# A change to a kernel

A Trainium2 kernel in raw Bass. Each change is traced through the code before it is run; then its result is given, and at the end why.

## The inputs

From the reference program:

~~~python
kernel_name = 'mk_metaformer_d4_conv_nhwc768_r4_90e6b5'
~~~

The reference program's inputs, by name, type and shape:

~~~text
x: float32 [1, 16, 16, 192]
L0_conv_wq: float32 [12, 16, 192]
L0_conv_bq: float32 [12, 16]
L0_conv_wk: float32 [12, 16, 192]
L0_conv_bk: float32 [12, 16]
L0_conv_wv: float32 [12, 16, 192]
L0_conv_bv: float32 [12, 16]
L0_conv_rel_pos_h: float32 [31, 16]
L0_conv_rel_pos_w: float32 [31, 16]
L0_conv_proj_w: float32 [192, 192]
L0_conv_proj_b: float32 [192]
L0_ffn_Wg: float32 [192, 8]
L0_ffn_W1: float32 [8, 192, 768]
L0_ffn_b1: float32 [8, 768]
L0_ffn_W2: float32 [8, 768, 192]
L0_ffn_b2: float32 [8, 192]
L1_conv_qkv_w: float32 [192, 576]
L1_conv_qkv_b: float32 [576]
L1_conv_proj_w: float32 [192, 192]
L1_conv_proj_b: float32 [192]
L1_conv_rel_pos_h: float32 [63, 16]
L1_conv_rel_pos_w: float32 [63, 16]
L1_ffn_Wr: float32 [192, 8]
L1_ffn_br: float32 [8]
L1_ffn_Wfc: float32 [8, 192, 768]
L1_ffn_bfc: float32 [8, 768]
L1_ffn_Wproj: float32 [8, 768, 192]
L1_ffn_bproj: float32 [8, 192]
L2_conv_qkv_w: float32 [192, 576]
L2_conv_qkv_b: float32 [576]
L2_conv_proj_w: float32 [192, 192]
L2_conv_proj_b: float32 [192]
L2_conv_rel_pos_h: float32 [63, 16]
L2_conv_rel_pos_w: float32 [63, 16]
L2_ffn_ln1_w: float32 [192]
L2_ffn_ln2_w: float32 [192]
L2_ffn_c_attn_w: float32 [576, 192]
L2_ffn_c_proj_w: float32 [192, 192]
L2_ffn_w_g: float32 [8, 192]
L2_ffn_c_fc: float32 [8, 192, 768]
L2_ffn_c_proj_e: float32 [8, 768, 192]
L3_conv_gate_w: float32 [8, 192]
L3_conv_w1: float32 [8, 768, 192]
L3_conv_b1: float32 [8, 768]
L3_conv_w2: float32 [8, 192, 768]
L3_conv_b2: float32 [8, 192]
L3_conv_ws1: float32 [768, 192]
L3_conv_bs1: float32 [768]
L3_conv_ws2: float32 [192, 768]
L3_conv_bs2: float32 [192]
L3_ffn_Wg_s: float32 [1, 192, 384]
L3_ffn_Wu_s: float32 [1, 192, 384]
L3_ffn_Wd_s: float32 [1, 384, 192]
L3_ffn_Wg_r: float32 [8, 192, 384]
L3_ffn_Wu_r: float32 [8, 192, 384]
L3_ffn_Wd_r: float32 [8, 384, 192]
L3_ffn_W_router: float32 [192, 8]
L3_ffn_expert_bias: float32 [8]
~~~

## The kernel

This version passes the check below. Parts that the changes do not touch are left out, as marked.

~~~python
from contextlib import ExitStack
import concourse.bass as bass
from concourse import mybir
F32 = mybir.dt.float32
F32R = mybir.dt.float32r
U32 = mybir.dt.uint32
ALU = mybir.AluOpType
ACT = mybir.ActivationFunctionType
AX = mybir.AxisListType
P = 128
SIDE = 16
T = SIDE * SIDE
TT = T // P
C = 192
KC = 2
CH = C // KC
CR = C - P
NH = 12
HD = C // NH
SLOT = 64
PAIRS = NH // 2
GROUPS = NH // 4
REL = 2 * SIDE - 1
RELS = 2 * REL
RELW = RELS * NH
RELH = RELW // KC
E = 8
# ... lines 28 to 32 left out
CONST = {}
_at = 0
for _name, _n in (("ident", P), ("earlier", P), ("ones", P), ("iota", E), ("onehot", TT * 2 * SIDE), ("rowhot", TT * SIDE), ("places", 64),
# ... lines 36 to 39 left out
ATTN = (dict(rel=True, eps=1e-6), dict(rel=True, eps=1e-6), dict(rel=True, eps=1e-6), dict(rel=False, eps=1e-5))
# ... lines 41 to 47 left out
BASE = [sum(m["n"] for m in MOE[:i] if not m["cap"]) for i in range(len(MOE) + 1)]
# ... lines 49 to 52 left out
BLOCKS = (("attn", 0), ("moe", 0), ("attn", 1), ("moe", 1), ("attn", 2), ("attn", 3), ("moe", 2), ("moe", 3), ("moe", 4))
LN_WEIGHT = {("attn", 3): 0, ("moe", 2): 1}
def metaformer_kernel(nc, a, out):
    ctx = ExitStack()
    with ctx:
        def sb(name, shape, dt=F32):
            return ctx.enter_context(nc.sbuf_tensor(name, shape, dt))
        def sem(name):
            return ctx.enter_context(nc.semaphore(name))
        x = sb("x", [P, TT, C])
        tln = sb("tln", [P, TT, C])
        xb = sb("xb", [P, TT, C])
# ... lines 65 to 70 left out
        xT = sb("xT", [P, KC, T])
        consts = sb("consts", [P, CONST_W])
        ident = consts[:, CONST["ident"]]
        wqkv = sb("wqkv", [CH, 4, KC, 3 * C])
        wproj = sb("wproj", [P, 4, GROUPS, C])
        bqkv = sb("bqkv", [P, 3, 3 * C])
        bproj = sb("bproj", [P, 3, C])
        bq4 = sb("bq4", [P, 3, C])
        bq_col = sb("bq_col", [CH, 3, KC])
        reltab = sb("reltab", [CH, 3, RELH])
        qTs = sb("qTs", [CH, KC, T])
        relall = sb("relall", [P, TT, RELS, NH])
        rel = sb("rel", [P, TT, 2, SIDE, NH])
        q_st = sb("q_st", [P, TT, NH, SLOT])
        k_st = sb("k_st", [P, TT, NH, SLOT])
        v_st = sb("v_st", [P, TT, NH, 32])
        qT = sb("qT", [P, PAIRS, T])
        kT = sb("kT", [P, PAIRS, T])
# ... lines 89 to 98 left out
        w1 = [sb(f"w1_{s}", [P, KC * 768]) for s in range(4)]
        w2 = [sb(f"w2_{s}", [P, 2 * HB * C]) for s in range(4)]
        w1 += [wqkv[:, :, :, :].rearrange("p i c n -> p (i c n)")[:, k * KC * 768:(k + 1) * KC * 768] for k in range(2)]
        w2 += [wproj[:, :, :, :].rearrange("p i g n -> p (i g n)")[:, 0:2 * HB * C],
               bqkv[:, :, :].rearrange("p i n -> p (i n)")[:, 0:2 * HB * C]]
        w1 += [kT[:, :, :].rearrange("p a t -> p (a t)"), hid[:, :, :].rearrange("p c t -> p (c t)")]
        w2 += [qT[:, :, :].rearrange("p a t -> p (a t)")[:, 0:2 * HB * C],
               relall[:, :, :, :].rearrange("p t r n -> p (t r n)")[:, 0:2 * HB * C]]
        wr = sb("wr", [P, 5, KC, E])
# ... lines 108 to 110 left out
        lnw = sb("lnw", [CH, 2, KC])
        w1_hi, w1_lo = sb("w1_hi", [P, KC, 768], F32R), sb("w1_lo", [P, KC, 768], F32R)
        xT_hi, xT_lo = sb("xT_hi", [P, KC, T], F32R), sb("xT_lo", [P, T], F32R)
# ... lines 114 to 122 left out
        first = sb("first", [P, TT, E])
# ... lines 124 to 130 left out
        disp = probs[:, 0].rearrange("p h t k -> p h (t k)")
        comb = probs[:, 1].rearrange("p h t k -> p h (t k)")
        combT = pT[:, 0].rearrange("p t h k -> p (t h) k")
        xdT = pT[0:CH, 1].rearrange("p t h k -> p t (h k)")
# ... lines 135 to 142 stand in the diff
        B_XD, B_HP, B_HT, B_YP, B_SUM = (0, 1), ((0, 1), (2, 3)), (5, 6), 7, 4
        x_in, ident_in, c_in, wqkv0_in = sem("x_in"), sem("identity_in"), sem("consts_in"), sem("first_wqkv_in")
        aw_in = [sem(f"attn_weights_in{i}") for i in range(4)]
        mw_in = [sem(f"moe_small_in{i}") for i in range(5)]
        w1_in = [sem(f"expert_w1_in{s}") for s in range(8)]
        w2_in = [sem(f"expert_w2_in{s}") for s in range(8)]
        rel_out = [sem(f"rel_to_dram{t}") for t in range(TT)]
        rel_in = [sem(f"rel_from_dram{t}") for t in range(TT)]
# ... lines 151 to 153 left out
        kst_ready = sem("k_onehots_ready")
        var_ready, rstd_ready, xn_ready = sem("var_ready"), sem("rstd_ready"), sem("xn_ready")
        xT_psum, xT_act, xT_dve = sem("xT_psum"), sem("xT_act"), sem("xT_dve")
        qTs_psum, qTs_ready = sem("qTs_psum"), sem("qTs_ready")
# ... lines 158 to 163 stand in the diff
        qT_psum, qT_dve, qT_act = sem("qT_psum"), sem("qT_dve"), sem("qT_act")
        s_psum, nmax_ready, exp_ready = sem("scores_psum"), sem("nmax_ready"), sem("exp_ready")
        rinv_ready, p_ready, p_ready_dve = sem("rinv_ready"), sem("probs_ready"), sem("probs_ready_dve")
        pT_psum, pT_dve, pT_act = sem("pT_psum"), sem("pT_dve"), sem("pT_act")
# ... lines 168 to 186 left out
        def w1_cols(w, b):
            w = w[:, :] if len(w.shape) == 2 else w[:, :, :].rearrange("p k n -> p (k n)")
            return w.rearrange("p (k n) -> p k n", k=KC)[:, :, b * 2 * P:(b + 1) * 2 * P]
        def ln_bank(t, rows):
            return bank[B_LN[t]][0:rows, 0:KC * P].rearrange("p (k n) -> p k n", k=KC)
        def keys_of(n, t):
            return (t + 1) * P if n == 3 else T
        def scores_bank(p, h):
            return bank[B_S[p % 2][h]][:, :].rearrange("p (t k) -> p t k", t=TT)
        def head_rows(h):
            return slice(h * SLOT, (h + 1) * SLOT)
        def kT_copies(n, by_act):
            return 3 + (2 if by_act else 1) * n
# ... lines 200 to 203 left out
        def rel_ap(i, t, along):
            step_h, step_w = SIDE * RELW, RELW
            if along == 0:
                first_at, step_h = t * (SIDE // TT) * NH, step_h + NH
            else:
                first_at, step_w = REL * NH, step_w + NH
            return bass.AP(scratch.tensor, i * T * RELW + t * P * RELW + first_at,
# ... lines 211 to 218 stand in the diff
            row = head * SLOT + HD + SIDE
            return kT[row:row + SIDE, 3 * (i // 2):3 * (i // 2) + 3, (i % 2) * P:(i % 2 + 1) * P]
        block = ctx.enter_context(nc.Block())
        @block.sync
        def _(sp):
            def load_expert(m, j, i):
                e = 2 * j + i
                s = e if m == 2 else (i + SHIFT[m]) % 2
                first = isinstance(j, int) and j == 0
                last = 2 * j + BASE[m] + i - 1
                two_slots = s < 2 and not (first and m in (0, 3))
                if s in (4, 5):
                    sp.wait_ge(qk_psum, 3 * TT)
                elif s in (6, 7):
                    sp.wait_ge(s_psum, len(ATTN) * PAIRS * TT)
                elif m == 3 and first:
                    sp.wait_ge(yp_psum, 1)
                elif two_slots:
                    sp.wait_ge(w1_lo_ready, 3 * last)
                n2 = a[f"M{m}_w2"].shape[2]
                sp.dma_start(w1[s][0:a[f"M{m}_w1"].shape[1], :], a[f"M{m}_w1"][bass.ds(e, 1)].rearrange("a p n -> (a p) n"))\
                    .then_inc(w1_in[s], 16)
                if two_slots:
                    sp.wait_ge(y_psum, 2 * last)
                sp.dma_start(w2[s][:, 0:n2], a[f"M{m}_w2"][bass.ds(e, 1)].rearrange("a p n -> (a p) n"))\
                    .then_inc(w2_in[s], 16)
            def load_attn(i):
                if i:
                    sp.dma_start(wqkv[:, i], a[f"A{i}_wqkv"]).then_inc(aw_in[i], 16)
                if ATTN[i]["rel"]:
                    sp.dma_start(bq_col[:, i], a[f"A{i}_bq"]).then_inc(aw_in[i], 16)
                    sp.dma_start(reltab[:, i], a[f"A{i}_reltab"]).then_inc(aw_in[i], 16)
                    sp.dma_start(bqkv[:, i], a[f"A{i}_bqkv"].partition_broadcast(P)).then_inc(aw_in[i], 16)
                    sp.dma_start(bproj[:, i], a[f"A{i}_bproj"].partition_broadcast(P)).then_inc(aw_in[i], 16)
                sp.dma_start(wproj[:, i], a[f"A{i}_wproj"]).then_inc(aw_in[i], 16)
            def load_small(m):
                sp.dma_start(wr[0:a[f"M{m}_wr"].shape[0], m], a[f"M{m}_wr"]).then_inc(mw_in[m], 16)
                if MOE[m]["rbias"]:
                    for t in range(TT):
                        sp.dma_start(rbias[:, m // 4, t], a[f"M{m}_rbias"].partition_broadcast(P)).then_inc(mw_in[m], 16)
                if MOE[m]["b"]:
                    n = MOE[m]["n"]
                    k = (0, 1, None, 2)[m]
                    sp.dma_start(b1[:, k, 0:n * 2 * HB], a[f"M{m}_b1"]).then_inc(mw_in[m], 16)
                    sp.dma_start(b2[0:n, k], a[f"M{m}_b2"]).then_inc(mw_in[m], 16)
            sp.dma_start(x[:, :, :], a["x"].rearrange("(t p) c -> p t c", p=P)).then_inc(x_in, 16)
            sp.dma_start(ident, a["consts"][:, CONST["ident"]]).then_inc(ident_in, 16)
            sp.dma_start(wqkv[:, 0], a["A0_wqkv"]).then_inc(wqkv0_in, 16)
            load_attn(0)
            sp.dma_start(consts[:, P:], a["consts"][:, P:]).then_inc(c_in, 16)
            load_small(0)
            for kind, n in BLOCKS:
                if kind == "attn":
                    if ATTN[n]["rel"]:
                        for t in range(TT):
                            sp.wait_ge(rel_dve, TT * n + t + 1)
                            sp.wait_ge(rel_act, TT * n + t + 1)
                            offsets = sides(n) * REL
                            sp.dma_start(scratch[n, t * P:(t + 1) * P, 0:offsets * NH],
# ... lines 278 to 284 stand in the diff
                        for i in range(2):
                            load_expert(n, 0, i)
                        load_attn(n + 1)
                        load_small(n + 1)
                    elif n == 2:
# ... lines 290 to 292 left out
                        sp.dma_start(lnw[:, :, :], a["lnw"]).then_inc(mw_in[2], 16)
                        for e in range(6):
                            load_expert(2, e // 2, e % 2)
                else:
# ... lines 297 to 303 left out
                    with sp.Fori(1, E // 2) as j:
# ... lines 305 to 308 left out
            for t in range(TT):
                sp.wait_ge(acc_done, 2 * (BASE[-1] - 1) + t + 1)
                sp.dma_start(out[t * P:(t + 1) * P, :], x[:, t, :]).then_inc(y_out, 16)
            sp.wait_ge(y_out, 16 * TT)
        @block.gpsimd
        def _(pool):
# ... lines 315 to 318 left out
            pool.memset(q_st[:, :, :, :], 0.0).then_inc(pool_ready, 1)
# ... lines 320 to 324 left out
            pool.memset(kT[:, :, :], 0.0).then_inc(pool_ready, 1)
# ... lines 326 to 328 left out
            for t in range(TT):
                at = CONST["onehot"].start + t * 2 * SIDE
                oh = consts[:, at:at + 2 * SIDE].unsqueeze(1).broadcast_to([P, NH, 2 * SIDE])
                pool.tensor_copy(k_st[:, t, :, HD:HD + 2 * SIDE], oh).then_inc(kst_ready, 1)
                at = CONST["rowhot"].start + t * SIDE
# ... lines 334 to 341 stand in the diff
                    for h in range(1 if p == 0 else 0, 2):
                        pool.wait_ge(rinv_ready, 2 * g + h + 1)
                        pr = probs[:, p % 2, h]
# ... lines 345 to 364 left out
            for kind, n in BLOCKS:
                if kind == "attn":
# ... lines 367 to 372 left out
                    attn(n)
# ... lines 374 to 394 left out
        def _(act):
            def x_transposed(k, weight):
                kind, n = BLOCKS[k]
                split_too = kind == "moe" and not MOE[n]["cap"]
                rows = P if split_too else CH
                for t in range(TT if split_too else 0):
                    act.wait_ge(xT_psum, TT * k + t + 1)
                    act.activation(xT_hi[:, :, t * P:(t + 1) * P], ln_bank(t, P), ACT.Copy).then_inc(xT_hi_ready, 1)
# ... lines 403 to 405 left out
                for c in range(KC if weight is not None else 0):
                    act.wait_ge(mw_in[2], 32)
                    ins = act.activation(xT[0:CH, c, 0:P], ln_bank(0, CH)[:, c], ACT.Copy, scale=lnw[:, weight, c:c + 1])
                if weight is None:
                    ins = act.activation(xT[0:rows, :, 0:P], ln_bank(0, rows), ACT.Copy)
                ins.then_inc(xT_act, 1)
            def attn(n):
                if ATTN[n]["rel"]:
                    for t in range(TT):
                        act.wait_ge(rel_psum, 4 * n + 2 * t + 2)
                        offsets = sides(n) * REL
# ... lines 417 to 437 stand in the diff
                        for t in range(TT):
                            act.activation(probs[:, p % 2, h, t, 0:keys_of(n, t)], scores_bank(p, h)[:, t, 0:keys_of(n, t)], ACT.Exp,
                                           bias=nmax[:, p % 2, h, t:t + 1],
                                           accum_out=rsum[:, p % 2, h, t:t + 1]).then_inc(exp_ready, 1)
                def outputs(g):
                    act.wait_ge(o_psum, n * GROUPS + g + 1)
                    act.activation(oT[:, g, :], bank[B_O[g]][:, 0:T], ACT.Copy).then_inc(o_ready, 1)
                exps(0)
                exps(1)
                for p in range(PAIRS):
                    act.wait_ge(pT_psum, n * PAIRS + p + 1)
                    act.activation(pT[:, p % 3, 0].rearrange("p h t -> p (h t)"), bank[B_PT[0]][:, :], ACT.Copy).then_inc(pT_act, 1)
                    if p + 2 < PAIRS:
# ... lines 451 to 454 left out
            def split(m, j, i, b):
# ... lines 456 to 458 left out
                act.activation(w1_cols(w1_hi, b), w1_cols(w1[s], b), ACT.Copy).then_inc(w1_hi_ready, 1)
            def places():
                act.wait_ge(xd_psum, 1)
                act.activation(xdT[:, 0], bank[B_XD[0]][0:CH, :], ACT.Copy, scale=lnw[:, 1, 0:1]).then_inc(xd_act, 1)
# ... lines 463 to 471 left out
                act.activation(combT[:, 2:4, :].rearrange("p a t -> p (a t)"), bank[B_HT[1]][:, :], ACT.Copy).then_inc(combT_act, 1)
                for ep in range(EP):
                    act.wait_ge(hpT_psum, 2 * ep + 1)
                    act.activation(hplaceT[:, 0:384], bank[B_HT[0]][:, 0:384], ACT.Copy).then_inc(hpT_act, 1)
                    if ep + 1 < EP:
                        gelu(ep + 1)
            def moe(m, k):
# ... lines 479 to 485 left out
                def expert(j, i, last=False):
                    g = BASE[m] + i
                    for b in range(HB):
# ... lines 489 to 491 left out
                        elif not cfg["b"]:
# ... lines 493 to 501 left out
                        if not cfg["split2"] and not last:
                            split(m, j + i, 1 - i, b)
                    for b in range(HB if cfg["split2"] and not last else 0):
# ... lines 505 to 511 left out
                if cfg["b"]:
                    kb = (0, 1, None, 2)[m]
                    act.wait_ge(gT_psum, kb + 1)
                    act.activation(gT[0:cfg["n"], :], bank[B_R][0:cfg["n"], T:2 * T], ACT.Copy).then_inc(gT_ready, 1)
# ... lines 516 to 518 left out
                if cfg["n"] > E:
                    expert(E // 2, 0, last=True)
                else:
                    expert(E // 2 - 1, 0)
                    expert(E // 2 - 1, 1, last=True)
            k = 0
            for kind, n in BLOCKS:
# ... lines 526 to 529 left out
                if kind == "attn":
                    attn(n)
                else:
                    moe(n, k)
                k += 1
        @block.tensor
# ... lines 536 to 542 stand in the diff
                    pe.wait_ge(xn_ready, 2 * n + t + 1)
                    for c in range(KC):
                        ins = pe.transpose(bank[B_LN[t]][0:wide, c * P:(c + 1) * P], xn[:, t, c * wide:(c + 1) * wide], ident)
                    ins.then_inc(xT_psum, 1)
                stay_warm(2 if BLOCKS[k][0] == "moe" else 1)
            def stay_warm(times, b=B_WARM):
                for _ in range(times):
                    pe.matmul(bank[b][:, 0:T], warm[:, 0:P], warm[:, :], start=True, stop=True)
            def attn(n, k):
                if n == 0:
                    pe.wait_ge(wqkv0_in, 16)
                else:
                    pe.wait_ge(aw_in[n], 96 if ATTN[n]["rel"] else 32)
                pe.wait_ge(xT_act, k + 1)
                pe.wait_ge(xT_dve, k + 1)
                if ATTN[n]["rel"]:
                    for h in range(KC):
                        for c in range(KC):
                            ins = pe.matmul(bank[B_QT0[h]][0:CH, 0:T], wqkv[:, n, c, h * CH:(h + 1) * CH],
                                            xT[0:CH, c, :], start=(c == 0), stop=(c == KC - 1))
                        ins.then_inc(qTs_psum, 1)
# ... lines 564 to 593 stand in the diff
                            tokens = qTs[:, half, :].rearrange("p (h w) -> p w h", w=SIDE)[:, kh, :]
                            offsets = reltab[:, 0, (REL + SIDE - 1 - kh) * NH // 2:(REL + 2 * SIDE - 1 - kh) * NH // 2]\
                                .rearrange("p (r a h) -> p h r a", r=SIDE, h=2)
                            for head in range(2):
                                row = head * SLOT + HD + SIDE
                                at = (kh - key_rows[0]) * SIDE
# ... lines 600 to 605 stand in the diff
                for b in range(3):
                    if b == 1:
                        pe.wait_ge(q_ready, TT * (n + 1))
                    for p in range(2):
                        for t in range(TT):
                            h = 2 * (2 * b + p)
# ... lines 612 to 642 stand in the diff
                                            kT[head_rows(h), p, 0:keys_of(n, t)], start=True, stop=True)
                            if t == TT - 1:
                                ins.then_inc(s_psum, 1)
                def project(g):
# ... lines 647 to 654 left out
                def probs_transposed(p):
                    if p:
                        pe.wait_ge(pT_act, n * PAIRS + p)
                        pe.wait_ge(pT_dve, n * PAIRS + p)
                    for h in range(2):
                        if p == 0 and h == 0:
                            pe.wait_ge(p_ready_dve, n + 1)
                        else:
                            pe.wait_ge(p_ready, (2 * PAIRS - 1) * n + 2 * p + h)
                        for t in range(TT):
                            for kt in range(keys_of(n, t) // P):
                                ins = pe.transpose(bank[B_PT[kt]][:, h * T + t * P:h * T + (t + 1) * P],
# ... lines 667 to 672 stand in the diff
                        pe.wait_ge(o_ready, GROUPS * n + 1)
                    for kt in range(TT):
                        first_q = kt * P if n == 3 else 0
                        for head in range(4):
                            ins = pe.matmul(bank[B_O[g]][32 * head:32 * (head + 1), first_q:T], v_st[:, kt, 4 * g + head, :],
# ... lines 678 to 690 stand in the diff
                        scores(p + 2)
                    probs_transposed(p)
                    if p % 2 == 0:
                        values_summed(p // 2 - 1)
                    if p == PAIRS - 2:
                        project(0)
                    if p == PAIRS - 1:
# ... lines 698 to 700 left out
            def places():
                stay_warm(5)
# ... lines 703 to 708 left out
                stay_warm(2)
                for t in range(TT):
                    pe.wait_ge(disp_ready, t + 1)
                    for c in range(KC):
                        ins = pe.matmul(bank[B_XD[c]][0:CH, :], xn[:, t, c * CH:(c + 1) * CH], disp[:, t],
                                        start=(t == 0), stop=(t == TT - 1))
                ins.then_inc(xd_psum, 1)
                def up(ep):
# ... lines 717 to 721 left out
                    for b in range(2):
                        for c in range(KC):
                            for ab in range(2):
                                e = 2 * ep + ab
                                ins = pe.matmul(bank[B_HP[ep % 2][b]][ab * CAP:(ab + 1) * CAP, 0:384],
                                                xdT[:, c, e * CAP:(e + 1) * CAP],
                                                w1[e][0:CH, c * 768 + b * 384:c * 768 + (b + 1) * 384],
                                                start=(c == 0), stop=(c == KC - 1))
                        ins.then_inc(hp_psum, 1)
                def add(ep):
# ... lines 732 to 745 left out
                for b in range(2):
                    for p in range(2):
                        for t in range(TT):
                            ep = 2 * b + p
                            ins = pe.transpose(bank[B_HT[b]][:, p * T + t * P:p * T + (t + 1) * P],
                                               comb[:, t, ep * P:(ep + 1) * P], ident)
                    ins.then_inc(combT_psum, 1)
                for ep in range(EP):
                    if ep + 1 < EP:
                        up(ep + 1)
                    for b in range(2):
# ... lines 757 to 761 left out
                        for c in range(HB):
                            ins = pe.transpose(bank[B_HT[b]][:, c * P:(c + 1) * P],
                                               hplace[:, (b * HB + c) * P:(b * HB + c + 1) * P], ident)
                        ins.then_inc(hpT_psum, 1)
                    if ep:
                        add(ep - 1)
# ... lines 768 to 778 left out
                add(EP - 1)
            def moe(m, k):
                cfg = MOE[m]
                pe.wait_ge(mw_in[m], {0: 48, 1: 80, 2: 32, 3: 48, 4: 48}[m])
                def router():
                    pe.wait_ge(xT_act, k + 1)
                    pe.wait_ge(xT_dve, k + 1)
                    for t in range(TT):
                        for c in range(KC):
                            rows = CH if cfg["cap"] else (P, CR)[c]
                            ins = pe.matmul(bank[B_R][:, t * E:(t + 1) * E], xT[0:rows, c, t * P:(t + 1) * P],
                                            wr[0:rows, m, c, :], start=(c == 0), stop=(c == KC - 1))
                    ins.then_inc(r_psum, 1)
                def expert(j, i, last=False):
# ... lines 793 to 848 left out
                    together = SC // 2 if last else SC
# ... lines 850 to 853 left out
                    for t in range(TT if last and not glu else 0):
# ... lines 855 to 864 left out
                if cfg["b"]:
                    pe.wait_ge(gates_ready, m + 1)
                    for t in range(TT):
                        ins = pe.transpose(bank[B_R][0:n, T + t * P:T + (t + 1) * P], gates[:, t, 0:n], ident)
# ... lines 869 to 879 left out
                for e in range(2 * looped(m), n):
                    expert(e // 2, e % 2, last=e == n - 1)
            pe.wait_ge(warm_ready, 1)
            nln = 0
            for k, (kind, n) in enumerate(BLOCKS):
                if (kind, n) == ("attn", 3):
# ... lines 886 to 888 left out
                (attn if kind == "attn" else moe)(n, k)
        @block.vector
        def _(dve):
            own = [0]
            def then(ins):
                own[0] += 1
                ins.then_inc(dve_own, 1)
            def settle():
                dve.wait_ge(dve_own, own[0])
            def ln(n, src, eps, dst=xn, twice=False, m=None, src_at=None, first=0):
                for t in range(first, TT):
                    if src_at is not None:
                        dve.wait_ge(dve_own, src_at[t])
                    then(dve.bn_stats(stats[:, t, :], src[:, t, :]))
                settle()
                for t in range(TT):
                    then(dve.bn_aggr(moments[:, t, :], stats[:, t, :]))
                settle()
                dve.tensor_scalar(var_eps[:, :], moments[:, :, 1], eps, None, ALU.add).then_inc(var_ready, 1)
# ... lines 908 to 910 left out
                for t in range(TT):
                    ins = dve.tensor_scalar(dst[:, t, 0:C], src[:, t, :], moments[:, t, 0:1], rstd[:, t:t + 1],
                                            ALU.subtract, ALU.mult)
                    if twice:
                        ins = dve.tensor_scalar(dst[:, t, C:], src[:, t, P:], moments[:, t, 0:1], rstd[:, t:t + 1],
                                                ALU.subtract, ALU.mult)
                    ins.then_inc(xn_ready, 1)
            def x_transposed(k, weight):
                kind, n = BLOCKS[k]
                split_too = kind == "moe" and not MOE[n]["cap"]
                rows = P if split_too else CH
# ... lines 922 to 928 left out
                for c in range(KC if weight is not None else 0):
                    dve.wait_ge(mw_in[2], 32)
                    ins = dve.tensor_scalar(xT[0:CH, c, P:T], ln_bank(1, CH)[:, c], lnw[:, weight, c:c + 1], None, ALU.mult)
                if weight is None:
                    ins = dve.tensor_copy(xT[0:rows, :, P:T], ln_bank(1, rows))
                ins.then_inc(xT_dve, 1)
            def attn(n):
                src = tln if n == 3 else x
                scale = float(HD) ** -0.5
                heads = "p (h d) -> p h d"
                if ATTN[n]["rel"]:
                    dve.wait_ge(aw_in[n], 96 if n else 80)
                    then(dve.tensor_scalar(bq4[:, n, :], bqkv[:, n, 0:C], scale, None, ALU.mult))
                    for h in range(KC):
                        dve.wait_ge(qTs_psum, KC * n + h + 1)
                        dve.tensor_scalar(qTs[:, h, :], bank[B_QT0[h]][0:CH, 0:T], bq_col[:, n, h:h + 1], None, ALU.add)\
                            .then_inc(qTs_ready, 1)
# ... lines 946 to 969 stand in the diff
                        ins = dve.tensor_tensor(k_st[:, t, :, 0:HD], kp, bqkv[:, n, C:2 * C].rearrange(heads, h=NH), ALU.add)
# ... lines 971 to 977 stand in the diff
                                                       ALU.mult, ALU.add)
# ... lines 979 to 1006 stand in the diff
                        if n == 3:
                            mask = consts[:, CONST["causal"]].unsqueeze(1).broadcast_to([P, TT, P])
                            own_keys = bank[B_S[p % 2][h]][:, 0:TT * (T - P) + TT * P].rearrange("p (a k) -> p a k", k=P)[:, 0:4:3]
                            then(dve.tensor_tensor(own_keys, own_keys, mask, ALU.add))
# ... lines 1011 to 1017 left out
                def recip(p, h):
                    dve.wait_ge(exp_ready, 4 * (n * PAIRS + p) + 2 * (h + 1))
# ... lines 1020 to 1023 left out
                dve.wait_ge(rinv_ready, 2 * n * PAIRS + 1)
# ... lines 1025 to 1028 left out
                for p in range(PAIRS):
                    for h in range(2):
                        if p and p + 2 < PAIRS:
                            row_max(p + 2, h)
                        if p + 1 < PAIRS:
                            recip(p + 1, h)
                    dve.wait_ge(pT_psum, n * PAIRS + p + 1)
# ... lines 1036 to 1042 left out
                for t in range(TT):
                    dve.wait_ge(proj_psum, TT * n + t + 1)
                    then(dve.tensor_tensor((tln if n == 3 else x)[:, t], bank[B_PROJ[t]][:, 0:C], (tln if n == 3 else xb)[:, t], ALU.add))
# ... lines 1046 to 1052 left out
            def moe(m):
# ... lines 1054 to 1057 left out
                if cfg["rbias"]:
                    dve.wait_ge(mw_in[m], {1: 80, 4: 48}[m])
                    then(dve.tensor_tensor(logits[:, :, :], lp, rbias[:, m // 4], ALU.add))
                else:
                    then(dve.tensor_copy(logits[:, :, :], lp))
                settle()
                for t in range(TT):
                    then(dve.max(top8[:, t, :], logits[:, t, :]))
                settle()
                dve.tensor_scalar(nmax_l[:, :], top8[:, :, 0], -1.0, None, ALU.mult).then_inc(negm_ready, 1)
                for t in range(TT):
                    then(dve.max_index(top_i[:, t, :], top8[:, t, :], logits[:, t, :]))
                settle()
                then(dve.tensor_copy(top_f[:, :, :], top_i[:, :, 0:2]))
                settle()
                for t in range(TT):
                    then(dve.tensor_scalar(first[:, t, :], iota, top_f[:, t, 0:1], None, ALU.is_equal))
                settle()
                for t in range(TT):
                    ins = dve.scalar_tensor_tensor(sel[:, t, :], iota, top_f[:, t, 1:2], first[:, t, :], ALU.is_equal, ALU.add)
                    if cfg["cap"] and t:
                        ins.then_inc(sel_ready, 1)
                    else:
                        then(ins)
# ... lines 1082 to 1084 left out
                if cfg["cap"]:
                    dve.wait_ge(pos_psum, 1)
                    then(dve.scalar_tensor_tensor(place[:, :, :], bank[B_R][:, 64:64 + TT * E].rearrange("p (t e) -> p t e", t=TT),
                                                  1.0, sel[:, :, :], ALU.add, ALU.mult))
# ... lines 1089 to 1094 left out
                def gate():
                    dve.wait_ge(expl_ready, 2 * (m + 1))
                    then(dve.tensor_tensor(chosen[:, :, :], expl[:, :, :], sel[:, :, :], ALU.mult))
                    settle()
                    then(dve.tensor_reduce(den[:, :], (expl if cfg["over_all"] else chosen)[:, :, :], AX.X, ALU.add))
                    settle()
                    then(dve.reciprocal(rden[:, :], den[:, :]))
# ... lines 1102 to 1127 left out
                def add(j, i, last=False):
                    g = BASE[m] + i
                    def low(t):
                        dve.wait_ge(y_psum, 2 * (2 * j + g) + t + 1)
                        dve.scalar_tensor_tensor(x[:, t, :], bank[B_Y[t]][:, C:2 * C], gates[:, t, bass.ds(2 * j + i, 1)],
                                                 x[:, t, :], ALU.mult, ALU.add).then_inc(acc_part, 1)
                    def high(t):
# ... lines 1135 to 1137 left out
                        dve.scalar_tensor_tensor(x[:, t, :], bank[B_Y[t]][:, 0:C], gates[:, t, bass.ds(2 * j + i, 1)],
                                                 x[:, t, :], ALU.mult, ALU.add).then_inc(acc_done, 1)
# ... lines 1140 to 1150 left out
                if cfg["cap"]:
# ... lines 1152 to 1154 left out
                    dve.tensor_scalar(xdT[:, 1], bank[B_XD[1]][0:CH, :], lnw[:, 1, 1:2], None, ALU.mult).then_inc(xd_dve, 1)
# ... lines 1156 to 1206 left out
def _layout(i):
    import numpy as np
    def rows(w):
# ... lines 1210 to 1217 left out
        both = np.concatenate([th[:REL], tw if n else tw[::-1]], 0).T
# ... lines 1219 to 1230 left out
    def cols(b):
# ... lines 1232 to 1293 left out
~~~

## The check

Each version is built for the chip and then run in the instruction-level simulator with its race detector on. The run must end, and the outputs must be finite and agree with the reference within bounds. A version can fail by a data race, a semaphore race, a deadlock, NaN or inf, wrong values, a read of memory that it has not written, or a refusal by the build. The simulator fills memory that was never written with NaN and refuses most reads of bytes that still belong to an earlier tile. The race detector takes semaphore waits and drains, with what follows from them, as order. Queue order serves between TensorE's matmuls and transposes, except in the row-tile case below; on another engine it does not order a compute instruction's write after an earlier compute instruction's read, whatever the distance. It also counts as data races, when nothing orders them, two engines on one PSUM bank and 32-partition quadrant, reads included; two matmuls from different row tiles of one tiling mode into one bank and quadrant; and two Pool instructions in which different Q7 cores both read or both write the same 16 partitions, the cores being counted from each operand's start partition. A wait on an engine's compute instruction covers its earlier compute instructions. Most reads of SBUF or PSUM bytes last written under another tensor's name are refused, padding included.

## Change 1, to the kernel above

~~~diff
--- before.py
+++ after.py
@@ -135,8 +135,8 @@
         hplaceT = silu_g[:, :, :].rearrange("p c t -> p (c t)")
         scratch = nc.dram_tensor("rel_scratch", [3, T, RELW], F32, kind="Internal").ap()
         bank = [ctx.enter_context(nc.psum_tensor(f"bank{i}", [P, 512], F32)) for i in range(8)]
-        B_QT0, B_QK, B_REL, B_V = (0, 2), (1, 2), (3, 4, 5, 6), 7
-        B_KT, B_QT = (0, 1, 2), (3, 4, 5)
+        B_QT0, B_QK, B_REL, B_V = (0, 2), (1, 2), (3, 4, 5, 6), (7, 5, 5, 5)
+        B_KT, B_QT_FIRST, B_QT_SECOND, B_QT_REST = (0, 1, 2), 3, (0, 1), 4
         B_S, B_PT, B_O, B_PROJ = ((6, 7), (0, 1)), (2, 3), (4, 5, 4), (6, 7)
         B_H, B_Y, B_R, B_B2 = (0, 1, 2), (3, 4), 5, 6
         B_LN, B_WARM = (7, 6), 0
@@ -158,6 +158,7 @@
         qk_psum, k_ready = sem("qk_psum"), sem("k_ready")
         rel_psum, rel_dve, rel_act = sem("rel_psum"), sem("rel_copied_dve"), sem("rel_copied_act")
         q_ready, q_rel_ready, q_clear = sem("q_ready"), sem("q_rel_ready"), sem("q_rel_cleared")
+        q_rel_pool = sem("q_rel_ready_pool")
         kw_psum, kw_act, kw_dve = sem("keys_w_psum"), sem("keys_w_act"), sem("keys_w_dve")
         v_psum, v_ready = sem("v_psum"), sem("v_ready")
         kT_psum, kT_dve, kT_act = sem("kT_psum"), sem("kT_dve"), sem("kT_act")
@@ -211,8 +212,10 @@
                            [[step_h, SIDE // TT], [step_w, SIDE], [1, SIDE * NH]])
         def sides(n):
             return 1 if n == 0 else 2
-        def rel_copies(n, t):
-            return sum(TT * sides(i) for i in range(n)) + (t + 1) * sides(n)
+        def rel_by_pool(n, t):
+            return (t + 1) + n * TT
+        def rel_by_dve(n, t):
+            return (t + 1 if n else 0) + max(0, n - 1) * TT
         def kw_bank(i, row):
             return bank[B_REL[i]][row:row + SIDE, 0:3 * P].rearrange("p (a k) -> p a k", a=3)
         def kw_rows(i, head):
@@ -278,7 +281,7 @@
                                          relall[:, t, 0:offsets].rearrange("p r n -> p (r n)")).then_inc(rel_out[t], 16)
                         for t in range(TT):
                             sp.wait_ge(rel_out[t], 16 * (n + 1))
-                            for along in range(sides(n)):
+                            for along in range(1 if t else sides(n)):
                                 sp.dma_start(rel[:, t, along].rearrange("p r n -> p (r n)"), rel_ap(n, t, along))\
                                     .then_inc(rel_in[t], 16)
                     if n < 2:
@@ -334,8 +337,13 @@
                 oh = consts[:, at:at + SIDE].unsqueeze(1).broadcast_to([P, NH, SIDE])
                 pool.tensor_copy(q_st[:, t, :, HD + SIDE:HD + 2 * SIDE], oh).then_inc(kst_ready, 1)
             def attn(n):
+                for t in range(TT if ATTN[n]["rel"] else 0):
+                    along = sides(n) - 1
+                    pool.wait_ge(rel_in[t], 16 * sum(sides(i) for i in range(n + 1)))
+                    pool.tensor_copy(q_st[:, t, :, HD + along * SIDE:HD + (along + 1) * SIDE],
+                                     rel[:, t, along].rearrange("p r n -> p n r")).then_inc(q_rel_pool, 1)
                 if not ATTN[n]["rel"]:
-                    pool.wait_ge(qT_psum, 3 * n)
+                    pool.wait_ge(qT_psum, 4 * n)
                     pool.memset(q_st[:, :, :, HD:HD + 2 * SIDE], 0.0).then_inc(q_clear, 1)
                 for p in range(PAIRS):
                     g = n * PAIRS + p
@@ -417,21 +425,33 @@
                         act.activation(relall[:, t, 0:offsets, NH // 2:NH],
                                        bank[B_REL[2 * t + 1]][:, 0:offsets * NH // 2].rearrange("p (r n) -> p r n", n=NH // 2),
                                        ACT.Copy).then_inc(rel_act, 1)
+                if sides(n) > 1 and ATTN[n]["rel"]:
+                    act.wait_ge(rel_out[1], 16 * (n + 1))
+                    act.dma_start(rel[:, 1, 1].rearrange("p r n -> p (r n)"), rel_ap(n, 1, 1)).then_inc(rel_in[1], 16)
                 if n == 0:
                     act.wait_ge(pool_ready, 4)
                     for i in range(4):
                         act.wait_ge(kw_psum, i + 1)
                         act.activation(kw_rows(i, 0), kw_bank(i, HD + SIDE), ACT.Copy).then_inc(kw_act, 1)
-                for b in range(3 if n == 0 else 0):
-                    act.wait_ge(kT_psum, b + 1)
-                    act.activation(kT[0:HD + SIDE, 2 * b:2 * b + 2, :],
-                                   bank[B_KT[b]][0:HD + SIDE, :].rearrange("p (a t) -> p a t", a=2), ACT.Copy).then_inc(kT_act, 1)
-                for b in (0, 2) if n else ():
+                def keys(b):
                     act.wait_ge(kT_psum, 3 * n + b + 1)
-                    act.activation(kT[:, 2 * b:2 * b + 2, :].rearrange("p a t -> p (a t)"), bank[B_KT[b]][:, :], ACT.Copy).then_inc(kT_act, 1)
-                for b in (0, 2):
-                    act.wait_ge(qT_psum, 3 * n + b + 1)
-                    act.activation(qT[:, 2 * b:2 * b + 2, :].rearrange("p a t -> p (a t)"), bank[B_QT[b]][:, :], ACT.Copy).then_inc(qT_act, 1)
+                    rows = HD + SIDE if n == 0 else P
+                    act.activation(kT[0:rows, 2 * b:2 * b + 2, :], bank[B_KT[b]][0:rows, :].rearrange("p (a t) -> p a t", a=2), ACT.Copy)\
+                        .then_inc(kT_act, 1)
+                keys(0)
+                if n == 0:
+                    keys(1)
+                else:
+                    keys(2)
+                act.wait_ge(qT_psum, 4 * n + 1)
+                act.activation(qT[:, 0:4, 0:P], bank[B_QT_FIRST][:, :].rearrange("p (a t) -> p a t", a=4), ACT.Copy).then_inc(qT_act, 1)
+                act.wait_ge(qT_psum, 4 * n + 2)
+                act.activation(qT[:, 0:2, P:T], bank[B_QT_SECOND[0]][:, 0:T].rearrange("p (a t) -> p a t", a=2), ACT.Copy).then_inc(qT_act, 1)
+                if n == 0:
+                    keys(2)
+                act.wait_ge(qT_psum, 4 * n + 4)
+                act.activation(qT[:, 4:6, :].rearrange("p a (t k) -> p t a k", t=TT),
+                               bank[B_QT_REST][:, :].rearrange("p (t a k) -> p t a k", t=TT, a=2), ACT.Copy).then_inc(qT_act, 1)
                 def exps(p):
                     for h in range(2):
                         act.wait_ge(nmax_ready, 2 * (n * PAIRS + p) + h + 1)
@@ -536,7 +556,7 @@
         def _(pe):
             def x_transposed(k, n):
                 wide = P if BLOCKS[k][0] == "moe" and BLOCKS[k][1] != 2 else CH
-                stay_warm(9 if BLOCKS[k] == ("attn", 3) else 5)
+                stay_warm(13 if BLOCKS[k] == ("attn", 3) else 5)
                 if k == 0:
                     pe.wait_ge(ident_in, 16)
                 for t in range(TT):
@@ -564,30 +584,28 @@
                 def values(*tiles):
                     for t in tiles:
                         for c in range(KC):
-                            ins = pe.matmul(bank[B_V][:, t * C:(t + 1) * C], xT[0:CH, c, t * P:(t + 1) * P],
+                            ins = pe.matmul(bank[B_V[n]][:, t * C:(t + 1) * C], xT[0:CH, c, t * P:(t + 1) * P],
                                             wqkv[:, n, c, 2 * C:3 * C], start=(c == 0), stop=(c == KC - 1))
                         ins.then_inc(v_psum, 1)
-                if ATTN[n]["rel"]:
-                    values(0)
-                    if n == 0:
-                        pe.wait_ge(aw_in[0], 80)
-                    pe.wait_ge(qTs_ready, 2 * (n + 1))
-                    for t in range(TT):
-                        for h in range(KC):
-                            cols = sides(n) * REL * NH // 2
-                            pe.matmul(bank[B_REL[2 * t + h]][:, 0:cols], qTs[:, h, t * P:(t + 1) * P], reltab[:, n, 0:cols],
-                                      start=True, stop=True).then_inc(rel_psum, 1)
-                    values(1)
+                if n == 0:
+                    values(0, 1)
+                    pe.wait_ge(aw_in[0], 80)
+                for t in range(TT if ATTN[n]["rel"] else 0):
+                    for h in range(KC):
+                        if t == 0:
+                            pe.wait_ge(qTs_ready, 2 * n + h + 1)
+                        cols = sides(n) * REL * NH // 2
+                        pe.matmul(bank[B_REL[2 * t + h]][:, 0:cols], qTs[:, h, t * P:(t + 1) * P], reltab[:, n, 0:cols],
+                                  start=True, stop=True).then_inc(rel_psum, 1)
                 for t in range(TT):
                     for c in range(KC):
                         ins = pe.matmul(bank[B_QK[t]][:, 0:2 * C], xT[0:CH, c, t * P:(t + 1) * P], wqkv[:, n, c, 0:2 * C],
                                         start=(c == 0), stop=(c == KC - 1))
                     ins.then_inc(qk_psum, 1)
-                if not ATTN[n]["rel"]:
-                    values(0, 1)
+                if ATTN[n]["rel"]:
+                    pe.wait_ge(rel_dve, TT * (n + 1))
+                    pe.wait_ge(rel_act, TT * (n + 1))
                 if n == 0:
-                    pe.wait_ge(rel_dve, TT)
-                    pe.wait_ge(rel_act, TT)
                     for i in range(4):
                         half, key_rows = i // 2, range(i % 2 * (SIDE // 2), (i % 2 + 1) * (SIDE // 2))
                         for kh in key_rows:
@@ -600,6 +618,8 @@
                                 ins = pe.matmul(kw_bank(i, row)[:, :, at:at + SIDE].rearrange("p a k -> p k a"), tokens,
                                                 offsets[:, head], start=True, stop=True)
                         ins.then_inc(kw_psum, 1)
+                if n == 3:
+                    values(0)
                 if n == 0:
                     pe.wait_ge(kst_ready, 2 * TT)
                 pe.wait_ge(k_ready, TT * (n + 1))
@@ -612,31 +632,47 @@
                             ins = pe.transpose(bank[B_KT[b]][:, p * T + t * P:p * T + (t + 1) * P],
                                                k_st[:, t, h:h + 2, :].rearrange("p h s -> p (h s)"), ident)
                     ins.then_inc(kT_psum, 1)
-                pe.wait_ge(v_ready, n + 1)
-                stay_warm((3, 6, 7, 0)[n], B_V)
+                if n in (1, 2):
+                    values(0, 1)
+                def queries(t):
+                    if ATTN[n]["rel"]:
+                        pe.wait_ge(q_rel_pool, rel_by_pool(n, t))
+                        if n:
+                            pe.wait_ge(q_rel_ready, rel_by_dve(n, t))
+                    elif t == 0:
+                        pe.wait_ge(q_clear, 1)
+                    for p in range(PAIRS):
+                        if t == 1 and p in (0, 2):
+                            pe.wait_ge(kT_act, kT_copies(n, True) - (2, 1)[p // 2] if n == 0 else kT_copies(n, True) - 1)
+                            pe.wait_ge(kT_dve, kT_copies(n, False) - (2, 1)[p // 2] if n == 0 else kT_copies(n, False) - (1, 0)[p // 2])
+                        if p >= 4:
+                            to = bank[B_QT_REST][:, (2 * t + p - 4) * P:(2 * t + p - 3) * P]
+                        elif t == 0:
+                            to = bank[B_QT_FIRST][:, p * P:(p + 1) * P]
+                        else:
+                            to = bank[B_QT_SECOND[p // 2]][:, p % 2 * P:(p % 2 + 1) * P]
+                        ins = pe.transpose(to, q_st[:, t, 2 * p:2 * p + 2, :].rearrange("p h s -> p (h s)"), ident)
+                        if p == 3 if t == 0 else p % 2 == 1:
+                            ins.then_inc(qT_psum, 1)
                 if n == 0:
                     pe.wait_ge(kw_act, 4)
                     pe.wait_ge(kw_dve, 4)
-                if ATTN[n]["rel"]:
-                    pe.wait_ge(q_rel_ready, rel_copies(n, TT - 1))
-                else:
-                    pe.wait_ge(q_clear, 1)
-                for b in range(3):
-                    for p in range(2):
-                        for t in range(TT):
-                            h = 2 * (2 * b + p)
-                            ins = pe.transpose(bank[B_QT[b]][:, p * T + t * P:p * T + (t + 1) * P],
-                                               q_st[:, t, h:h + 2, :].rearrange("p h s -> p (h s)"), ident)
-                    ins.then_inc(qT_psum, 1)
+                queries(0)
+                stay_warm((0, 1, 1, 0)[n], B_S[0][0])
+                queries(1)
+                if n == 3:
+                    values(1)
                 def scores(p):
                     if p == 0:
-                        pe.wait_ge(kT_act, kT_copies(n, True))
-                        pe.wait_ge(kT_dve, kT_copies(n, False))
-                        pe.wait_ge(qT_act, 2 * n + 1)
-                    if p == 2:
+                        pe.wait_ge(kT_act, kT_copies(n, True) - 1)
+                        pe.wait_ge(kT_dve, kT_copies(n, False) - 1)
+                        pe.wait_ge(qT_act, 3 * n + 2)
+                        if n == 0:
+                            pe.wait_ge(v_ready, 1)
+                    if p == 1:
                         pe.wait_ge(qT_dve, n + 1)
                     if p == 4:
-                        pe.wait_ge(qT_act, 2 * n + 2)
+                        pe.wait_ge(qT_act, 3 * n + 3)
                     for t in range(TT):
                         for h in range(2):
                             ins = pe.matmul(scores_bank(p, h)[:, t, 0:keys_of(n, t)], qT[head_rows(h), p, t * P:(t + 1) * P],
@@ -667,6 +703,8 @@
                                                    probs[:, p % 2, h, t, kt * P:(kt + 1) * P], ident)
                     ins.then_inc(pT_psum, 1)
                 def values_summed(g):
+                    if g == 0:
+                        pe.wait_ge(v_ready, n + 1)
                     pe.wait_ge(pT_act, n * PAIRS + 2 * g + 2)
                     pe.wait_ge(pT_dve, n * PAIRS + 2 * g + 2)
                     if g == 2:
@@ -678,13 +716,14 @@
                                             pT[:, (2 * g + head // 2) % 3, kt, head % 2, first_q:T], start=(kt == 0),
                                             stop=(kt == TT - 1), skip_group_check=(n == 3))
                     ins.then_inc(o_psum, 1)
-                pe.wait_ge(qT_dve, n + 1)
+                pe.wait_ge(kT_act, kT_copies(n, True))
+                pe.wait_ge(kT_dve, kT_copies(n, False))
                 stay_warm(2 if n == 3 else 1, B_PT[0])
                 for p in range(PAIRS):
                     if p == 0:
                         probs_transposed(0)
                         scores(2)
-                        pe.wait_ge(qT_act, 2 * n + 2)
+                        pe.wait_ge(qT_act, 3 * n + 3)
                         continue
                     if p + 2 < PAIRS:
                         pe.wait_ge(exp_ready, 4 * (n * PAIRS + p + 1))
@@ -946,24 +985,17 @@
                     settle()
                 if n == 0:
                     dve.wait_ge(pool_ready, 5)
-                def values():
-                    dve.wait_ge(v_psum, TT * (n + 1))
-                    for t in range(TT):
-                        vp = bank[B_V][:, t * C:(t + 1) * C].rearrange(heads, h=NH)
+                def values(*tiles):
+                    for t in tiles:
+                        dve.wait_ge(v_psum, TT * n + t + 1)
+                        vp = bank[B_V[n]][:, t * C:(t + 1) * C].rearrange(heads, h=NH)
                         if ATTN[n]["rel"]:
                             ins = dve.tensor_tensor(v_st[:, t, :, 0:HD], vp, bqkv[:, n, 2 * C:3 * C].rearrange(heads, h=NH), ALU.add)
                         else:
                             ins = dve.tensor_copy(v_st[:, t, :, 0:HD], vp)
-                    ins.then_inc(v_ready, 1)
-                if ATTN[n]["rel"]:
-                    for t in range(TT):
-                        dve.wait_ge(rel_psum, 4 * n + 2 * t + 1)
-                        offsets = sides(n) * REL
-                        dve.tensor_copy(relall[:, t, 0:offsets, 0:NH // 2],
-                                        bank[B_REL[2 * t]][:, 0:offsets * NH // 2].rearrange("p (r n) -> p r n", n=NH // 2))\
-                            .then_inc(rel_dve, 1)
-                    values()
-                for t in range(TT):
+                        if t == TT - 1:
+                            ins.then_inc(v_ready, 1)
+                def key(t):
                     dve.wait_ge(qk_psum, TT * n + t + 1)
                     kp = bank[B_QK[t]][:, C:2 * C].rearrange(heads, h=NH)
                     if ATTN[n]["rel"]:
@@ -971,7 +1003,7 @@
                     else:
                         ins = dve.tensor_copy(k_st[:, t, :, 0:HD], kp)
                     ins.then_inc(k_ready, 1)
-                for t in range(TT):
+                def query(t):
                     qp = bank[B_QK[t]][:, 0:C].rearrange(heads, h=NH)
                     if ATTN[n]["rel"]:
                         ins = dve.scalar_tensor_tensor(q_st[:, t, :, 0:HD], qp, scale, bq4[:, n, :].rearrange(heads, h=NH),
@@ -979,28 +1011,50 @@
                     else:
                         ins = dve.tensor_scalar(q_st[:, t, :, 0:HD], qp, scale, None, ALU.mult)
                     ins.then_inc(q_ready, 1)
-                if not ATTN[n]["rel"]:
-                    values()
-                for i in range(4 if n == 0 else 0):
-                    dve.wait_ge(kw_psum, i + 1)
-                    dve.tensor_copy(kw_rows(i, 1), kw_bank(i, SLOT + HD + SIDE)).then_inc(kw_dve, 1)
-                for b in range(3 if n == 0 else 0):
-                    dve.wait_ge(kT_psum, b + 1)
-                    dve.tensor_copy(kT[SLOT:SLOT + HD + SIDE, 2 * b:2 * b + 2, :],
-                                    bank[B_KT[b]][SLOT:SLOT + HD + SIDE, :].rearrange("p (a t) -> p a t", a=2)).then_inc(kT_dve, 1)
-                if n:
-                    dve.wait_ge(kT_psum, 3 * n + 2)
-                    dve.tensor_copy(kT[:, 2:4, :].rearrange("p a t -> p (a t)"), bank[B_KT[1]][:, :]).then_inc(kT_dve, 1)
+                def biased():
+                    for t in range(TT if ATTN[n]["rel"] else 0):
+                        then(dve.tensor_tensor(xb[:, t, :], src[:, t, :], bproj[:, n, :], ALU.add))
+                def keysT(b):
+                    dve.wait_ge(kT_psum, 3 * n + b + 1)
+                    first = SLOT if n == 0 else 0
+                    last = SLOT + HD + SIDE if n == 0 else P
+                    dve.tensor_copy(kT[first:last, 2 * b:2 * b + 2, :], bank[B_KT[b]][first:last, :].rearrange("p (a t) -> p a t", a=2))\
+                        .then_inc(kT_dve, 1)
+                def offsets_in(t):
+                    dve.wait_ge(rel_in[t], 16 * sum(sides(i) for i in range(n + 1)))
+                    dve.tensor_copy(q_st[:, t, :, HD:HD + SIDE], rel[:, t, 0].rearrange("p r n -> p n r")).then_inc(q_rel_ready, 1)
                 for t in range(TT if ATTN[n]["rel"] else 0):
-                    dve.wait_ge(rel_in[t], 16 * sum(sides(i) for i in range(n + 1)))
-                    for along in range(sides(n)):
-                        dve.tensor_copy(q_st[:, t, :, HD + along * SIDE:HD + (along + 1) * SIDE],
-                                        rel[:, t, along].rearrange("p r n -> p n r")).then_inc(q_rel_ready, 1)
-                if ATTN[n]["rel"]:
-                    for t in range(TT):
-                        then(dve.tensor_tensor(xb[:, t, :], src[:, t, :], bproj[:, n, :], ALU.add))
-                dve.wait_ge(qT_psum, 3 * n + 2)
-                dve.tensor_copy(qT[:, 2:4, :].rearrange("p a t -> p (a t)"), bank[B_QT[1]][:, :]).then_inc(qT_dve, 1)
+                    dve.wait_ge(rel_psum, 4 * n + 2 * t + 1)
+                    offsets = sides(n) * REL
+                    dve.tensor_copy(relall[:, t, 0:offsets, 0:NH // 2],
+                                    bank[B_REL[2 * t]][:, 0:offsets * NH // 2].rearrange("p (r n) -> p r n", n=NH // 2))\
+                        .then_inc(rel_dve, 1)
+                key(0)
+                query(0)
+                biased()
+                key(1)
+                query(1)
+                if n == 0:
+                    for i in range(4):
+                        dve.wait_ge(kw_psum, i + 1)
+                        dve.tensor_copy(kw_rows(i, 1), kw_bank(i, SLOT + HD + SIDE)).then_inc(kw_dve, 1)
+                    keysT(0)
+                    keysT(1)
+                    values(0, 1)
+                elif n < 3:
+                    keysT(1)
+                    offsets_in(0)
+                    values(0, 1)
+                    offsets_in(1)
+                else:
+                    values(0)
+                    keysT(1)
+                dve.wait_ge(qT_psum, 4 * n + 3)
+                dve.tensor_copy(qT[:, 2:4, P:T], bank[B_QT_SECOND[1]][:, 0:T].rearrange("p (a t) -> p a t", a=2)).then_inc(qT_dve, 1)
+                if n == 0:
+                    keysT(2)
+                if n == 3:
+                    values(1)
                 def row_max(p, *heads):
                     for h in heads or range(2):
                         dve.wait_ge(s_psum, 2 * (n * PAIRS + p) + h + 1)
~~~

### Trace

1. The hunks in order.
 - Banks: `B_V` becomes (7,5,5,5). QT splits into bank 3, banks (0,1) and bank 4.
 - New semaphore `q_rel_pool`. `rel_copies` becomes `rel_by_pool` and `rel_by_dve`.
 - SP issues `rel[:,1,1]` no longer. The Act queue does, on `rel_in[1]`.
 - Pool copies one `rel` side into `q_st`. Its clear waits `qT_psum` 4n.
 - Act has a new key and query evacuation order, with three `qT_act` per attention.
 - PE has changed warm-ups, `values` moved by n, rel waits for every rel attention, `queries(t)`, and new waits in `scores`, `values_summed` and before the pair loop.
 - DVE is reordered into `key`, `query`, `biased`, `keysT`, `offsets_in`, `values`.

2. `rel_in`. For n=0, SP gives 16 to each t. For n=1, t=0 gets 32 from SP, and t=1 gets 16 from SP and 16 from Act. The waits `16 * sum(sides(i) ...)` are 16, 48, 80, which are the full totals, so DMAs sharing the semaphore cannot satisfy them early. Act waits `rel_out[1]` at 16*(n+1), when the scratch rows for t=1 have landed, and `rel_ap(n,1,1)` starts at token P. The counts agree.

3. `q_st` columns. Pool at n=0 uses along=0, columns 16:32; at n=1 and n=2 it uses 32:48, while DVE writes 16:32 and 0:16. These are disjoint. `rel_by_pool` gives 1,2 / 3,4 / 5,6 against two increments per attention. `rel_by_dve` gives 1,2 at n=1 and 3,4 at n=2 against two from `offsets_in`. Overwriting `rel` in the next attention follows these waits through PE.

4. `qT_psum`. `p == 3 if t == 0 else p % 2 == 1` gives one increment at t=0 and three at t=1 (p=1,3,5), so four. Pool's 4*3=12 means that all n=2 transposes are done. Act waits 4n+1, 4n+2, 4n+4 and DVE waits 4n+3, which are the right trips.

5. Does `queries(1)` overwrite banks 0 and 1 while keys are being read? n=0: p=0 waits `kT_act` 1 and `kT_dve` 1 (`keys(0)`, `keysT(0)`); p=2 waits 2 and 2. n=1: `kT_copies` gives 5 and 4; p=0 needs act 4 (`keys(0)`), p=2 needs dve 4 (`keysT(1)`). Bank 2 is waited in full by the lines before the pair loop, ahead of `B_PT` (2,3). The shared reads at n=0 are partitions 0:32 by Act and 64:96 by DVE, different quadrants. Closed.

6. Banks 3 and 4 for `queries(0)`: at n=0 the `kw_act` and `kw_dve` waits of 4 free them; at n=1 and n=2 the new `rel_dve` and `rel_act` waits do. Bank 5 for values at n=1 and n=2 is the old `B_REL[2]`, freed by the same waits. Bank 7 at n=0 is held until `pe.wait_ge(v_ready, 1)` in `scores(0)`. Bank 6 for the warm-up at n=1 and n=2 is behind `rel_act`. No collision is seen.

7. Is there a cycle at n=0? Act does `keys(0)`, `keys(1)`, query bank 3, query bank 0, then `keys(2)`. DVE does `keysT(0)`, `keysT(1)`, values, then waits 3. PE needs only 1/1 and 2/2 before those increments. At n=3, DVE's `values(0)` has its matmul before the key transposes, and `values(1)` follows `queries(1)`. No cycle.

8. Moved reads of SBUF: `values` reads `wqkv[:, n, c, 2 * C:3 * C]` and `xT`. Who next writes those bytes? `w1 += [wqkv[...]...[:, k * KC * 768:(k + 1) * KC * 768]]` lays expert slots 4 and 5 over `wqkv`: columns 0:1536 and 1536:3072. One attention has KC*3C = 1152 columns, so n=2 sits at 2304:3456. Its V part for c=0 is 2304+384 = 2688 to 2880, wholly inside slot 5.

9. What guards slot 5? `elif s in (4, 5): sp.wait_ge(qk_psum, 3 * TT)`, value 6. That is reached by the second QK matmul group of n=2. Before the change, `values(0)` and `values(1)` for rel attentions preceded QK on PE, and a wait on a PE instruction covers earlier ones, so 6 covered every read of `wqkv[:,2]`. Afterwards `if n in (1, 2): values(0, 1)` stands after QK, after the rel waits and after the key transposes. `qk_psum` 6 no longer covers it.

10. Does another printed SP wait close it? In the n == 2 branch SP does its rel DMAs, whose last waits are `rel_dve`, `rel_act` and `rel_out[1]` at 48; all of these come from rel matmuls, before QK. Then `for e in range(6): load_expert(2, e // 2, e % 2)` takes s = e. Slots 0 and 1 wait on counts of earlier MoE experts, slots 2 and 3 wait on none, and slots 4 and 5 wait on `qk_psum`. The `w2` loads of slots 2 to 5 add no wait. Lines 290 to 292 are left out. No printed wait involves `v_psum`, `v_ready` or `kT_psum`.

11. So the DMA into `w1[5][0:CH, :]` writes partitions 0:96, columns 1536:3072, while PE may still be due to read columns 2688:2880 there as the moving operand. PE stands behind `k_ready`, `q_ready` and twelve transposes, whereas SP is free once `qk_psum` is 6. Slot 4 (columns 0:1536) holds only n=0 and part of n=1, already finished. `wproj` 0:1152 and `bqkv` 0:1152 hold n=0 and n=1 only, so those overlays are safe. At n=3 `wqkv[:,3]` begins at 3456, above slot 5, so its late values are safe.

12. Weighing: bank reuse, counts and the split `rel_in` hold. The one fault is the unordered write of expert slot 5 over the V weights of attention 2, present on every schedule as a missing edge. Wrong values could follow, but the race detector should report it first. The residual doubt is the left-out lines 290 to 292. Forecast: a data race in SBUF between the slot 5 DMA and `values` at n=2.

Verdict before the run: it fails with a data race (chance of passing: 7 in 100).

### Result

The version failed with a data race.

~~~text
PsumBankConflict: PSUM bank conflict (core 0): DVE READ(bank5) and the earlier PE WRITE(bank5) both use PSUM bank 5, partitions 0-31, and nothing orders them: the earlier instruction is PE instruction #682 and engine DVE is only synchronized with PE instructions through #680.
Prior Instruction I-2530 :  PE Matmult out=[dt.float32@bank5_set+192:[[512, 128], [1, 192]]] in=[dt.float32@wqkv_set+2112:[[4608, 96], [1, 192]], dt.float32@xT_set+384:[[512, 96], [1, 128]]] start_tensor_calc=False stop_tensor_calc=True tile_size=(128, 128) tile_position=(0, 0)  update:S[v_psum]++1
Current Instruction I-4858 : DVE TensorTensor wait:S[v_psum]>=3 out=[dt.float32@v_st_set:[[768, 128], [32, 12], [1, 16]]] in=[dt.float32@bank5_set:[[512, 128], [1, 192]], dt.float32@bqkv_set+960:[[1728, 128], [1, 192]]] op=AluOpType.add 
~~~

## Trying a fix

The message puts a DVE read of bank5 columns 0:192 against the PE matmul that writes 192:384. Its `v_psum` wait of 3 is `TT * n + t + 1` at n=1, t=0. PE #680 ends tile 0 and gives that third increment; #682 ends tile 1 and gives the fourth. At n=1 and n=2 PE issues both tiles after the key transposes, so `keysT(1)` cannot order the second. The changed per-tile wait set this off; the old code waited for `TT * (n + 1)`. The read must wait for all tiles of its call, while n=3 keeps separate calls: `values(1)` on PE follows a full `kT_dve` wait, which covers DVE's first read. The separate fault of steps 8 to 11 also needs mending: `qk_psum` 6 no longer covers attention 2's V reads, but `v_psum` 6 does.

~~~diff
--- before.py
+++ after.py
@@ -232,5 +232,5 @@
                 two_slots = s < 2 and not (first and m in (0, 3))
                 if s in (4, 5):
-                    sp.wait_ge(qk_psum, 3 * TT)
+                    sp.wait_ge(v_psum, 3 * TT)
                 elif s in (6, 7):
                     sp.wait_ge(s_psum, len(ATTN) * PAIRS * TT)
@@ -988,5 +988,5 @@
                 def values(*tiles):
                     for t in tiles:
-                        dve.wait_ge(v_psum, TT * n + t + 1)
+                        dve.wait_ge(v_psum, TT * n + tiles[-1] + 1)
                         vp = bank[B_V[n]][:, t * C:(t + 1) * C].rearrange(heads, h=NH)
                         if ATTN[n]["rel"]:
~~~

`values(0, 1)` now waits for 2, 4 and 6; the n=3 calls keep 7 and 8, so no DVE wait needs a matmul that depends on it. The SP wait of 6 follows the last read of `wqkv[:, 2]` by PE and needs no expert load, so it should add no cycle. The remaining risk is a second hidden bank or buffer conflict in the reordered attention, or an effect of left-out lines, which seems modest. Chance of passing: 84 in 100.

The patched version passed the check.

The passing run confirms that both `v_psum` waits satisfy the check; the patched version was not run on a chip. The DVE edit cures the bank 5 fault, giving up only DVE's start on tile 0 at n=1 and n=2 while PE still writes tile 1; the n=3 split stays. The SP edit also delays slot 4, whose bytes `qk_psum` 6 already protected. No run tested that edit alone, so its need is not proven.

## Why change 1 failed

The rule is the check's own: two engines on one PSUM bank and 32-partition quadrant need an order, reads included, even at disjoint columns. Before change 1, the full wait ahead of DVE's first read gave it. At n=0 the per-tile wait did no harm, because `keysT(0)` had already waited on a later PE transpose.

A chip could be harmed, if the two accesses overlap in time: the Trainium skill's PSUM page says a TensorE write and a VectorE read on one bank and quadrant at once raise `PSUM_COLLISION`, even at disjoint columns, and colliding reads mostly return wrong data.

The trace in hindsight. The outcome was foreseen, but by another cause than the one reported. Steps 8 to 11 decided it, on `w1[5]` over `wqkv[:,2]`; the message reports bank 5.

Step 6, "No collision is seen", is false: it checked who held bank 5 before, not DVE's tile-0 read against PE's tile-1 write at n=1.

Step 12 is false where it says that bank reuse holds and where it says "The one fault": bank 5 is a further fault. Its word on the split `rel_in` stands. Its forecast of "a data race in SBUF" was not met: the conflict reported is in PSUM bank 5.

The slot 5 race is likely real, since `qk_psum` 6 precedes those matmuls. No run shows it alone, and it rests partly on the left-out lines 290 to 292. The patched version does not have it: `sp.wait_ge(v_psum, 3 * TT)` waits for all six value groups.

To carry over. When one wait for several tiles is split into a wait per tile, check whether the tiles share a PSUM bank and quadrant: the first tile's read must still be ordered against the producer's next write there, even at disjoint columns.
